# A change to a kernel

A Trainium2 kernel in Tile for eight cores. Each change is traced through the code before it is run; then its result is given, and at the end why.

## The inputs

From the reference program:

~~~python
kernel_name = 'mk_conv_attn_hybrid_d2_conv_nchw512_r4_565495'
~~~

The reference program's inputs, by name, type and shape, before any split over the cores:

~~~text
x: bfloat16 [8, 128, 16, 16]
L0_conv_wq: bfloat16 [64, 128]
L0_conv_bq: bfloat16 [64]
L0_conv_wk: bfloat16 [64, 128]
L0_conv_bk: bfloat16 [64]
L0_conv_wv: bfloat16 [128, 128]
L0_conv_wkm: bfloat16 [1, 128]
L0_conv_bkm: bfloat16 [1]
L0_conv_gamma: bfloat16 [1]
L1_attn_q_w: bfloat16 [128, 128]
L1_attn_q_b: bfloat16 [128]
L1_attn_k_w: bfloat16 [128, 128]
L1_attn_k_b: bfloat16 [128]
L1_attn_v_w: bfloat16 [128, 128]
L1_attn_v_b: bfloat16 [128]
L1_attn_out_w: bfloat16 [128, 128]
L1_attn_out_b: bfloat16 [128]
L1_ffn_router_w: bfloat16 [128, 8]
L1_ffn_w1: bfloat16 [8, 128, 256]
L1_ffn_w2: bfloat16 [8, 256, 128]
L1_ffn_w3: bfloat16 [8, 128, 256]
~~~

## The kernel

This version passes the check below.

~~~python
import math
from concourse import bass, mybir
from concourse.libnrt import (
    PhysicalAddress,
    get_dma_mask_from_physical,
    logical_to_physical_core_id,
)
BF = mybir.dt.bfloat16
F32 = mybir.dt.float32
ALU = mybir.AluOpType
ACT = mybir.ActivationFunctionType
AX = mybir.AxisListType
ENG = mybir.EngineType
ORDER = """
mtmm/P/0/22 mt/D xo0/A umm/P/1/5 gmm0/P/2 xtr0/P/3 u/D g0/D xte0/A sim0/P/4/5 xo1/A wvtr/P/5 gmm1/P/6/2 gamc/D
xtr1/P/7 nmax0/D wvT/A xte1/D g1/D exp0/A vm00/P/0 vm10/P/1 ve00/A sim1/P/2 rs0/D ptr0/P/3 vm01/P/5 nmax1/D
ve10/A awtr/P/7/1 pte0/D vm11/P/6/3 ve01/D exp1/A av0/P/4 aob0/P/0/2 aob1/P/3 ve11/A x10/D ptr1/P/1 rwm/P/2
rs1/D pte1/A bn0/D x1T0/P/5 rwc/D awT/A ag0/D av1/P/4 pw0/G x11/D bn1/D tbl/A x1T1/P/6/4 xn0/D ag1/D ltr0/P/1/2
pw1/G lte0/D qkv0/P/2/6 xn1/D k0/A q0/A ltr1/P/7/4 lte1/A v0/D prB0/D qkv1/P/4/3 k1/A den0/P/1 sB0/P/7 q1/A
rdm0/D rdr0/D eB0/A prA1/D rx0/G v1/D sA1/P/2/5 TB0/D rbm0/P/1 prB1/D eA1/A num0/P/7 rbe0/D sB1/P/4/1 TA1/G
att0/D den1/P/2/1 eB1/A ao0/P aoT0/P rdm1/D x20/D xf0/A rdr1/D bm0/D lg0/P/1 rx1/G TB1/D rbm1/P/7 m80/D ah0/D
dl0/D num1/P/2 pv0/G rbe1/D mk0/D att1/D th0/A yn0/D aoT1/P ao1/P cm0/D ytr0/P/4/1 xf1/D cbA0/P/0 x21/D xt0/A
lg1/P/5 bm1/D cbB0/P/7 csA0/A m81/D gp00/P/1 ah1/D dl1/D xsB0/D gp20/P/2 pv1/G sg00/A gp10/P/6 gp30/P/3 mk1/D
sg20/A xsA0/D up30/P/4 up20/P/0 yn1/D th1/A up10/P/7 sg10/A cm1/D hb20/D ytr1/P/1 up00/P/5 ue10/A cbA1/P/2
cbB1/P/6 xt1/D sg30/A hb00/D dn20/P/0 gp01/P/1 ue30/A hb10/D gp11/P/7 dn00/P/0 xsA1/D sg01/A dn10/P/0 gp21/P/3
sg11/A hb30/D up11/P/5 xsB1/D sg21/A up01/P/4 gp31/P/1 ue01/A dn30/P/0 hb11/D up21/P/2/1 sg31/A up31/P/7 fi0/D
dn11/P/3 hb01/D ue21/A hb31/D dn01/P/3 hb21/D dn31/P/3 dn21/P/3 fi1/D
"""
def input_shard_spec():
    return {}
def kernel(tc, ins, outs):
    nc = tc.nc
    out = outs[0]
    x = ins["x"].rearrange("b c h w -> c b (h w)")
    with (
        tc.tile_pool(name="const", bufs=1) as cp,
        tc.tile_pool(name="work", bufs=1) as wp,
        tc.tile_pool(name="psum", bufs=1, space=bass.MemoryType.PSUM) as pp,
    ):
        t = {}
        b = {}
        banks = [pp.tile([128, 512], F32, name=f"bank{i}") for i in range(8)]
        cur = [0, 0]
        def bank(name, dt=F32):
            tl = banks[cur[0]]
            for _ in range(cur[1]):
                nc.tensor.matmul(tl[:, 0:128], lhsT=t["zero"][:], rhs=t["zero"][:], start=True, stop=True)
            b[name] = tl if dt == F32 else tl[:].bitcast(dt)
            return b[name]
        def wt(shape, dt, name):
            t[name] = wp.tile(shape, dt, name=name)
            return t[name]
        def load(eng, name, shape, src, dt=BF):
            t[name] = cp.tile(shape, dt, name=name)
            eng.dma_start(out=t[name][:], in_=src)
            return t[name]
        xh = [cp.tile([128, 4, 256], BF, name=f"xh{i}") for i in range(2)]
        w_aps = {n: ins[f"L1_ffn_{n}"] for n in ("w1", "w2", "w3")}
        zero = t["zero"] = cp.tile([128, 128], BF, name="zero")
        ident = cp.tile([128, 128], BF, name="ident")
        identh = cp.tile([128, 128], BF, name="identh")
        identf = cp.tile([128, 128], F32, name="identf")
        blk = cp.tile([128, 128], BF, name="blk")
        wd = cp.tile([128, 8, 128], BF, name="wd")
        b3 = blk[:].rearrange("p (h d) -> p h d", d=16)
        ones = cp.tile([128, 128], BF, name="ones")
        obz = cp.tile([128, 128], BF, name="obz")
        onesf = cp.tile([128, 128], F32, name="onesf")
        mhalf = cp.tile([128, 1], F32, name="mhalf")
        eps5 = cp.tile([128, 1], F32, name="eps5")
        kpad = cp.tile([128, 352], BF, name="kpad")
        vpad = cp.tile([128, 352], BF, name="vpad")
        every = [cp.tile([128, 8, 128], BF, name=f"every{i}") for i in range(2)]
        abf = cp.tile([128, 3], F32, name="abf")
        rwf = cp.tile([128, 8], F32, name="rwf")
        aw, ab = {}, {}
        with tc.manual_schedule():
            wk = load(nc.sync, "wk", [64, 128], ins["L0_conv_wk"][:, :])
            wq = load(nc.gpsimd, "wq", [64, 128], ins["L0_conv_wq"][:, :])
            nc.sync.dma_start(out=xh[0][:], in_=x[:, 0:4, :])
            wkm = load(nc.gpsimd, "wkm", [128, 1], ins["L0_conv_wkm"].rearrange("o c -> c o"))
            bq = load(nc.sync, "bq", [64, 1], ins["L0_conv_bq"].rearrange("(p o) -> p o", o=1))
            nc.sync.dma_start(out=xh[1][:], in_=x[:, 4:8, :])
            wv = load(nc.sync, "wv", [128, 128], ins["L0_conv_wv"][:, :])
            gam = load(nc.sync, "gam", [128, 1], ins["L0_conv_gamma"][:].partition_broadcast(128))
            pid = nc.scalar.partition_id()
            nc.scalar.preload_act_table_set("exp_and_others")
            nc.vector.memset(ident[:], 1.0)
            nc.vector.memset(zero[:], 0.0)
            nc.vector.memset(blk[:], 1.0)
            nc.gpsimd.affine_select(out=ident[:], in_=ident[:], compare_op=ALU.is_equal, fill=0.0,
                                    base=0, pattern=[[-1, 128]], channel_multiplier=1)
            nc.gpsimd.affine_select(out=b3, in_=b3, compare_op=ALU.is_ge, fill=0.0, base=0,
                                    pattern=[[-16, 8], [0, 16]], channel_multiplier=1)
            nc.gpsimd.affine_select(out=b3, in_=b3, compare_op=ALU.is_ge, fill=0.0, base=15,
                                    pattern=[[16, 8], [0, 16]], channel_multiplier=-1)
            nc.vector.memset(ones[:], 1.0)
            nc.vector.memset(obz[:], 0.0)
            nc.vector.memset(mhalf[:], -0.5)
            nc.vector.memset(eps5[:], 1e-5)
            nc.vector.memset(kpad[:, 0:96], 0.0)
            nc.vector.memset(vpad[:, 0:96], 0.0)
            nc.vector.memset(onesf[:], 1.0 / 128)
            for i in range(2):
                nc.vector.memset(every[i][:], 0.0)
            nc.vector.tensor_copy(identf[:], ident[:])
            nc.vector.tensor_scalar_mul(identh[:], ident[:], 0.5)
            for n in ("q", "k", "v", "out"):
                aw[n] = load(nc.sync, f"{n}_w", [128, 128], ins[f"L1_attn_{n}_w"][:, :])
            for n in ("q", "k", "v"):
                ab[n] = load(nc.gpsimd, f"{n}_b", [128, 1], ins[f"L1_attn_{n}_b"].rearrange("(p o) -> p o", o=1))
            nc.gpsimd.dma_start(out=obz[0:1, :], in_=ins["L1_attn_out_b"].rearrange("(o p) -> o p", o=1))
            rw = load(nc.sync, "rw", [128, 8], ins["L1_ffn_router_w"][:, :])
            w1 = load(nc.sync, "w1", [128, 8, 256], w_aps["w1"].rearrange("e d f -> d e f"))
            w3 = load(nc.sync, "w3", [128, 8, 256], w_aps["w3"].rearrange("e d f -> d e f"))
            w2 = load(nc.sync, "w2", [128, 8, 2, 128], w_aps["w2"].rearrange("e (p j) d -> p e j d", j=2))
            for d in range(8):
                nc.gpsimd.tensor_scalar(wd[:, d, :], blk[:], math.cos(math.pi / 16 * d), 1.0, ALU.mult, ALU.mult)
            for i, n in enumerate(("q", "k", "v")):
                nc.gpsimd.tensor_copy(abf[:, i:i + 1], ab[n][:])
            nc.gpsimd.tensor_copy(rwf[:], rw[:])
            with tc.collective(replica_groups=[list(range(8))], shared_outs=[every[0][:], every[1][:]], sems=2) as cc:
                def cpy(e, dst, src):
                    if e == "A":
                        nc.scalar.copy(dst, src)
                    elif e == "D":
                        nc.vector.tensor_copy(dst, src)
                    else:
                        nc.gpsimd.tensor_copy(dst, src)
                def addb(e, dst, src, bias, relu=False):
                    if e == "A":
                        nc.scalar.activation(dst, src, ACT.Relu if relu else ACT.Identity, bias=bias)
                    elif relu:
                        nc.vector.tensor_scalar(dst, src, bias, 0.0, ALU.add, ALU.max)
                    else:
                        nc.vector.tensor_scalar_add(dst, src, bias)
                S = {}
                def step(fn):
                    S[fn.__name__] = fn
                    return fn
                mm = nc.tensor.matmul
                tr = nc.tensor.transpose
                vec = nc.vector
                def win(tl, r0, n):
                    a = tl[:, 32 * r0:32 * r0 + 128]
                    return bass.AP(a.tensor, a.offset, [a.ap[0], [32, n], [1, 128]])
                @step
                def mtmm(e):
                    ps = bank("mt")
                    mm(ps[:, 0:128], lhsT=wq[:], rhs=wk[:], start=True, stop=True)
                @step
                def umm(e):
                    mm(bank("u")[:, 0:1], lhsT=wk[:], rhs=bq[:], start=True, stop=True)
                @step
                def gamc(e):
                    cpy(e, wt([128, 1], F32, "gamf")[:], gam[:])
                @step
                def mt(e):
                    vec.tensor_scalar_mul(wt([128, 128], BF, "mt")[:], b["mt"][:, 0:128], 0.125)
                @step
                def u(e):
                    vec.scalar_tensor_tensor(wt([128, 1], F32, "u")[:], b["u"][:, 0:1], 0.125, wkm[:], ALU.mult, ALU.add)
                @step
                def wvtr(e):
                    tr(bank("wv", BF)[:, 0:128], wv[:], ident[:])
                @step
                def wvT(e):
                    nc.scalar.activation(wt([128, 128], BF, "wvT")[:], b["wv"][:, 0:128], ACT.Copy, scale=t["gamf"][:])
                @step
                def awtr(e):
                    ps = bank("aw", BF)
                    for i, n in enumerate(("q", "k", "v", "out")):
                        tr(ps[:, i * 128:(i + 1) * 128], aw[n][:], ident[:])
                @step
                def awT(e):
                    cpy(e, wt([128, 4, 128], BF, "awT")[:].rearrange("p a b -> p (a b)"), b["aw"][:, 0:512])
                @step
                def tbl(e):
                    nc.scalar.activation(wt([128, 1], F32, "dummy")[:], t["x11"][:, 0:1], ACT.Silu)
                @step
                def xo(e, h):
                    nc.scalar.copy(wt([128, 4, 32], BF, f"xo{h}")[:], xh[h][:, :, bass.ds(pid * 32, 32)])
                def xof(h):
                    return t[f"xo{h}"][:].rearrange("p b m -> p (b m)")
                @step
                def gmm(e, h):
                    mm(bank(f"g{h}")[:, 0:128], lhsT=t["mt"][:], rhs=xof(h), start=True, stop=True)
                @step
                def g(e, h):
                    addb(e, wt([128, 128], BF, f"g{h}")[:], b[f"g{h}"][:, 0:128], t["u"][:])
                @step
                def sim(e, h):
                    ps = bank(f"sim{h}")
                    for j in range(4):
                        mm(ps[32 * j:32 * j + 32, 0:256], lhsT=t[f"g{h}"][:, j * 32:(j + 1) * 32], rhs=xh[h][:, j, :],
                           start=True, stop=True)
                @step
                def nmax(e, h):
                    vec.tensor_reduce(wt([128, 1], F32, f"nmax{h}")[:], b[f"sim{h}"][:, 0:256], axis=AX.X, op=ALU.max, negate=True)
                @step
                def exp(e, h):
                    nc.scalar.activation(wt([128, 256], BF, f"P{h}")[:], b[f"sim{h}"][:, 0:256], ACT.Exp, bias=t[f"nmax{h}"][:],
                                         accum_out=wt([128, 1], F32, f"ssum{h}")[:])
                @step
                def rs(e, h):
                    vec.reciprocal(wt([128, 1], F32, f"rs{h}")[:], t[f"ssum{h}"][:])
                def vmm(p, h):
                    ps = bank(f"v{p}{h}")
                    for i in range(4):
                        j, hh = divmod(p * 4 + i, 2)
                        mm(ps[:, i * 128:(i + 1) * 128], lhsT=xh[h][:, j, hh * 128:(hh + 1) * 128], rhs=t["wvT"][:],
                           start=True, stop=True)
                def vev(e, p, h):
                    cpy(e, wt([128, 4, 128], BF, f"vT{p}{h}")[:].rearrange("p a o -> p (a o)"), b[f"v{p}{h}"][:])
                S["vm0"] = lambda e, h: vmm(0, h)
                S["vm1"] = lambda e, h: vmm(1, h)
                S["ve0"] = lambda e, h: vev(e, 0, h)
                S["ve1"] = lambda e, h: vev(e, 1, h)
                @step
                def xtr(e, h):
                    tr(bank(f"xt{h}", BF)[:, 0:128], xof(h), ident[:])
                @step
                def xte(e, h):
                    cpy(e, wt([128, 128], BF, f"xT{h}")[:], b[f"xt{h}"][:, 0:128])
                @step
                def ptr(e, h):
                    ps = bank(f"pt{h}", BF)
                    for i in range(2):
                        tr(ps[:, i * 128:(i + 1) * 128], t[f"P{h}"][:, i * 128:(i + 1) * 128], ident[:])
                @step
                def pte(e, h):
                    cpy(e, wt([128, 2, 128], BF, f"PT{h}")[:].rearrange("p a b -> p (a b)"), b[f"pt{h}"][:, 0:256])
                @step
                def av(e, h):
                    ps = bank(f"av{h}")
                    for j in range(4):
                        for i in range(2):
                            mm(ps[32 * j:32 * j + 32, 0:128], lhsT=t[f"PT{h}"][:, i, 32 * j:32 * j + 32],
                               rhs=t[f"vT{j // 2}{h}"][:, 2 * (j % 2) + i, :], start=(i == 0), stop=(i == 1))
                @step
                def x1(e, h):
                    vec.scalar_tensor_tensor(wt([128, 128], F32, f"x1{h}")[:], b[f"av{h}"][:, 0:128], t[f"rs{h}"][:], t[f"xT{h}"][:],
                                             ALU.mult, ALU.add)
                def bn(src, tag):
                    vec.bn_stats(wt([128, 6], F32, f"st{tag}")[:], src)
                def ag(tag):
                    vec.bn_aggr(wt([128, 2], F32, f"mv{tag}")[:], t[f"st{tag}"][:])
                def pw(tag):
                    ve = wt([128, 1], F32, f"ve{tag}")
                    nc.gpsimd.tensor_tensor(ve[:], t[f"mv{tag}"][:, 1:2], eps5[:], ALU.add)
                    nc.gpsimd.tensor_tensor(wt([128, 1], F32, f"rstd{tag}")[:], ve[:], mhalf[:], ALU.pow)
                def norm(dst, src, tag):
                    vec.tensor_scalar(dst, src, t[f"mv{tag}"][:, 0:1], t[f"rstd{tag}"][:], ALU.subtract, ALU.mult)
                S["bn"] = lambda e, h: bn(t[f"x1{h}"][:], f"a{h}")
                S["ag"] = lambda e, h: ag(f"a{h}")
                S["pw"] = lambda e, h: pw(f"a{h}")
                S["xn"] = lambda e, h: norm(wt([128, 128], BF, f"xn{h}")[:], t[f"x1{h}"][:], f"a{h}")
                S["bm"] = lambda e, h: bn(t[f"x2{h}"][:], f"b{h}")
                S["ah"] = lambda e, h: ag(f"b{h}")
                S["pv"] = lambda e, h: pw(f"b{h}")
                S["yn"] = lambda e, h: norm(wt([128, 128], BF, f"yn{h}")[:], t[f"x2{h}"][:], f"b{h}")
                @step
                def ltr(e, h):
                    tr(bank(f"l{h}", BF)[:, 0:128], t[f"xn{h}"][:], ident[:])
                @step
                def lte(e, h):
                    cpy(e, wt([128, 128], BF, f"lT{h}")[:], b[f"l{h}"][:, 0:128])
                @step
                def qkv(e, h):
                    ps = bank(f"qkv{h}")
                    for i in range(3):
                        mm(ps[:, i * 128:(i + 1) * 128], lhsT=t["awT"][:, i, :], rhs=t[f"lT{h}"][:], start=True, stop=True)
                @step
                def q(e, h):
                    addb(e, wt([128, 128], BF, f"q{h}")[:], b[f"qkv{h}"][:, 0:128], abf[:, 0:1], relu=True)
                @step
                def k(e, h):
                    addb(e, kpad[:, 96 + 128 * h:224 + 128 * h], b[f"qkv{h}"][:, 128:256], abf[:, 1:2], relu=True)
                @step
                def v(e, h):
                    addb(e, vpad[:, 96 + 128 * h:224 + 128 * h], b[f"qkv{h}"][:, 256:384], abf[:, 2:3])
                def first(grp, h):
                    return 4 if grp == "B" and h == 1 else 0
                def groups(h):
                    return "B" if h == 0 else "AB"
                def pr(e, grp, h):
                    dst = wt([128, 4, 128], BF, f"pr{grp}{h}")
                    qb = t[f"q{h}"][:].unsqueeze(1).to_broadcast([128, 4, 128])
                    (vec if e == "D" else nc.gpsimd).tensor_tensor(dst[:], qb, win(kpad, first(grp, h), 4), ALU.mult)
                def dist(grp, i):
                    return (7 if grp == "A" else 3) - i
                def smm(grp, h):
                    ps = bank(f"s{grp}{h}")
                    for i in range(4):
                        mm(ps[:, i * 128:(i + 1) * 128], lhsT=wd[:, dist(grp, i), :], rhs=t[f"pr{grp}{h}"][:, i, :],
                           start=True, stop=True)
                def src4(name, h, ps):
                    tl = t.get(f"{name}{h}")
                    return tl[:] if tl is not None else b[ps][:].rearrange("p (a c) -> p a c", c=128)
                def ev4(e, name, h, ps):
                    cpy(e, wt([128, 4, 128], BF, f"{name}{h}")[:].rearrange("p a c -> p (a c)"), b[ps][:])
                def tmul(e, grp, h):
                    (vec if e == "D" else nc.gpsimd).tensor_tensor(wt([128, 4, 128], BF, f"T{grp}{h}")[:], src4(f"e{grp}", h, f"s{grp}{h}"),
                                      win(vpad, first(grp, h), 4), ALU.mult)
                for grp in "AB":
                    S["pr" + grp] = lambda e, h, grp=grp: pr(e, grp, h)
                    S["s" + grp] = lambda e, h, grp=grp: smm(grp, h)
                    S["T" + grp] = lambda e, h, grp=grp: tmul(e, grp, h)
                    S["e" + grp] = lambda e, h, grp=grp: ev4(e, f"e{grp}", h, f"s{grp}{h}")
                @step
                def den(e, h):
                    ps = bank(f"den{h}")
                    todo = [(grp, i) for grp in groups(h) for i in range(4)]
                    for n, (grp, i) in enumerate(todo):
                        mm(ps[:, 0:8], lhsT=t[f"pr{grp}{h}"][:, i, :], rhs=wd[:, dist(grp, i), ::16],
                           start=(n == 0), stop=(n == len(todo) - 1))
                @step
                def rdm(e, h):
                    vec.tensor_scalar_max(wt([128, 8], F32, f"dm{h}")[:], b[f"den{h}"][:, 0:8], 1e-6)
                @step
                def rdr(e, h):
                    vec.reciprocal(wt([128, 8], F32, f"rd{h}")[:], t[f"dm{h}"][:])
                @step
                def rx(e, h):
                    cpy(e, wt([128, 128], F32, f"rx{h}")[:].rearrange("p (a c) -> p a c", c=16),
                                          t[f"rd{h}"][:].unsqueeze(2).to_broadcast([128, 8, 16]))
                @step
                def rbm(e, h):
                    mm(bank(f"rb{h}")[:, 0:128], lhsT=t[f"rx{h}"][:], rhs=identf[:], start=True, stop=True)
                @step
                def rbe(e, h):
                    cpy(e, wt([128, 128], F32, f"rb{h}")[:], b[f"rb{h}"][:, 0:128])
                @step
                def num(e, h):
                    ps = bank(f"num{h}")
                    todo = [(grp, i) for grp in groups(h)[::-1] for i in range(4)]
                    if h == 1:
                        todo = [(grp, i) for grp in NUM_ORDER for i in range(4)]
                    for n, (grp, i) in enumerate(todo):
                        mm(ps[:, 0:128], lhsT=ident[:], rhs=t[f"T{grp}{h}"][:, i, :], start=(n == 0), stop=(n == len(todo) - 1))
                @step
                def att(e, h):
                    vec.tensor_tensor(wt([128, 128], BF, f"att{h}")[:], b[f"num{h}"][:, 0:128], t[f"rb{h}"][:], ALU.mult)
                @step
                def aob(e, h):
                    mm(bank(f"ao{h}")[:, 0:128], lhsT=ones[:], rhs=obz[:], start=True, stop=False)
                @step
                def ao(e, h):
                    mm(b[f"ao{h}"][:, 0:128], lhsT=t[f"att{h}"][:], rhs=t["awT"][:, 3, :], start=False, stop=True)
                @step
                def x2(e, h):
                    vec.tensor_tensor(wt([128, 128], F32, f"x2{h}")[:], b[f"ao{h}"][:, 0:128], t[f"x1{h}"][:], ALU.add)
                @step
                def rwm(e):
                    mm(bank("rwm")[:, 0:8], lhsT=onesf[:], rhs=rwf[:], start=True, stop=True)
                @step
                def rwc(e):
                    rc = wt([128, 16], F32, "rwc")
                    vec.tensor_tensor(rc[:, 8:16], rwf[:], b["rwm"][:, 0:8], ALU.subtract)
                    vec.tensor_scalar_mul(rc[:, 0:8], rc[:, 8:16], 0.5)
                @step
                def x1T(e, h):
                    ps = bank(f"x1T{h}")
                    mm(ps[:, 0:128], lhsT=t[f"x1{h}"][:], rhs=identf[:], start=True, stop=False)
                    mm(ps[:, 0:128], lhsT=obz[:], rhs=ones[:], start=False, stop=False)
                @step
                def aoT(e, h):
                    ps = b[f"x1T{h}"]
                    mm(ps[:, 0:128], lhsT=t["awT"][:, 3, :], rhs=t[f"att{h}"][:], start=False, stop=True)
                @step
                def xf(e, h):
                    cpy(e, wt([128, 128], F32, f"x2Tf{h}")[:], b[f"x1T{h}"][:, 0:128])
                @step
                def lg(e, h):
                    mm(bank(f"lg{h}")[:, 0:16], lhsT=t[f"x2Tf{h}"][:], rhs=t["rwc"][:], start=True, stop=True)
                @step
                def m8(e, h):
                    vec.max(wt([128, 8], F32, f"m8{h}")[:], b[f"lg{h}"][:, 0:8])
                @step
                def mk(e, h):
                    vec.tensor_scalar(wt([128, 8], F32, f"mk{h}")[:], b[f"lg{h}"][:, 0:8], t[f"m8{h}"][:, 1:2], None, ALU.is_ge)
                @step
                def dl(e, h):
                    m = t[f"m8{h}"]
                    vec.tensor_scalar(wt([128, 8], F32, f"dl{h}")[:], b[f"lg{h}"][:, 8:16], m[:, 0:1], m[:, 1:2],
                                      ALU.subtract, ALU.subtract)
                @step
                def th(e, h):
                    nc.scalar.activation(wt([128, 8], F32, f"th{h}")[:], t[f"dl{h}"][:], ACT.Tanh, scale=t[f"rstdb{h}"][:])
                @step
                def cm(e, h):
                    vec.scalar_tensor_tensor(wt([128, 8], BF, f"cm{h}")[:], t[f"th{h}"][:], 1.0, t[f"mk{h}"][:], ALU.add, ALU.mult)
                @step
                def ytr(e, h):
                    tr(bank(f"yt{h}", BF)[:, 0:128], t[f"yn{h}"][:], ident[:])
                @step
                def xt(e, h):
                    cpy(e, wt([128, 128], BF, f"x2T{h}")[:], b[f"yt{h}"][:, 0:128])
                def cbm(grp, h):
                    ps = bank(f"cb{grp}{h}")
                    for i in range(4):
                        n = "AB".index(grp) * 4 + i
                        mm(ps[:, i * 128:(i + 1) * 128], lhsT=t[f"cm{h}"][:, n:n + 1].to_broadcast([128, 128]), rhs=identh[:],
                           start=True, stop=True)
                def xs(e, h, grp, src):
                    x2b = t[f"x2T{h}"][:].unsqueeze(1).to_broadcast([128, 4, 128])
                    (vec if e == "D" else nc.gpsimd).tensor_tensor(wt([128, 4, 128], BF, f"xs{grp}{h}")[:], src, x2b, ALU.mult)
                S["cbA"] = lambda e, h: cbm("A", h)
                S["cbB"] = lambda e, h: cbm("B", h)
                for grp in "AB":
                    S["cs" + grp] = lambda e, h, grp=grp: ev4(e, f"cs{grp}", h, f"cb{grp}{h}")
                    S["xs" + grp] = lambda e, h, grp=grp: xs(e, h, grp, src4(f"cs{grp}", h, f"cb{grp}{h}"))
                def gp(p, h):
                    ps = bank(f"gp{p}{h}")
                    for i in range(2):
                        for j in range(2):
                            mm(ps[:, (2 * i + j) * 128:(2 * i + j + 1) * 128], lhsT=w1[:, 2 * p + i, j::2], rhs=t[f"x2T{h}"][:],
                               start=True, stop=True)
                def sg(p, h):
                    nc.scalar.activation(wt([128, 512], BF, f"sg{p}{h}")[:], b[f"gp{p}{h}"][:], ACT.Silu)
                def up(p, h):
                    ps = bank(f"up{p}{h}")
                    for i in range(2):
                        for j in range(2):
                            n = 2 * p + i
                            mm(ps[:, (2 * i + j) * 128:(2 * i + j + 1) * 128], lhsT=w3[:, n, j::2],
                               rhs=t[f"xs{'AB'[n // 4]}{h}"][:, n % 4, :], start=True, stop=True)
                def hb(e, p, h):
                    sg4 = t[f"sg{p}{h}"][:].rearrange("p (a c) -> p a c", c=128)
                    dst = wt([128, 512], BF, f"hb{p}{h}")[:].rearrange("p (a c) -> p a c", c=128)
                    (vec if e == "D" else nc.gpsimd).tensor_tensor(dst, src4(f"ue{p}", h, f"up{p}{h}"), sg4, ALU.mult)
                left = {0: 4, 1: 4}
                def dn(p, h):
                    if left[h] == 4:
                        bank(f"y{h}")
                    left[h] -= 1
                    for i in range(2):
                        for j in range(2):
                            mm(b[f"y{h}"][:, 0:128], lhsT=w2[:, 2 * p + i, j, :],
                               rhs=t[f"hb{p}{h}"][:, (2 * i + j) * 128:(2 * i + j + 1) * 128],
                               start=(left[h] == 3 and i == 0 and j == 0), stop=(left[h] == 0 and i == 1 and j == 1))
                for p in range(4):
                    S[f"gp{p}"] = lambda e, h, p=p: gp(p, h)
                    S[f"sg{p}"] = lambda e, h, p=p: sg(p, h)
                    S[f"up{p}"] = lambda e, h, p=p: up(p, h)
                    S[f"hb{p}"] = lambda e, h, p=p: hb(e, p, h)
                    S[f"ue{p}"] = lambda e, h, p=p: ev4(e, f"ue{p}", h, f"up{p}{h}")
                    S[f"dn{p}"] = lambda e, h, p=p: dn(p, h)
                @step
                def fi(e, h):
                    vec.tensor_tensor(wt([128, 128], BF, f"mine{h}")[:], b[f"y{h}"][:, 0:128], t[f"x2Tf{h}"][:], ALU.add)
                    if h == 0:
                        gather(0)
                        store(0, [("G", 0, 4)])
                def gather(h):
                    recv = cc.sems[h]
                    for arm in tc.SwitchCoreId([ENG.Pool]):
                        rank = arm.logical % 8
                        base = arm.logical - rank
                        def phys(r):
                            return logical_to_physical_core_id(base + r, arm.node_id_4)
                        if rank == 0:
                            cc.wait_entry_barrier(synchronizes=[every[h][:]])
                            n = sum(bin(get_dma_mask_from_physical(phys(r), phys(0))).count("1") for r in range(1, 8))
                            cc.wait_inc(recv, n, acquire=[every[h][:]])
                        else:
                            pa = PhysicalAddress.from_phys(phys(0), node_id=arm.node_id_4)
                            cc.remote_dma(every[h][:, rank, :], t[f"mine{h}"][:], remote_sem=recv, pid=pa.pnc,
                                          routing_id=pa.rid,
                                          dma_engine_mask=get_dma_mask_from_physical(arm.pa.phys, pa.phys))
                od = out.rearrange("b c h w -> c b (h w)")
                def store(h, engs):
                    fin = wt([128, 4, 256], BF, f"fin{h}")
                    f4 = fin[:].rearrange("p b (r m) -> p b r m", r=8)
                    nc.gpsimd.tensor_copy(f4[:, :, 0, :], t[f"mine{h}"][:].rearrange("p (b m) -> p b m", b=4))
                    ev = every[h][:].rearrange("p r (b m) -> p b r m", b=4)
                    for e, b0, b1 in engs:
                        cpy(e, f4[:, b0:b1, 1:8, :], ev[:, b0:b1, 1:8, :])
                    nc.sync.dma_start(out=od[:, 4 * h:4 * h + 4, :], in_=fin[:])
                steps = []
                for tok in ORDER.split():
                    name, e, bk, w = (tok.split("/") + ["0", "0"])[:4]
                    steps.append((name, e, int(bk), int(w)))
                seq = [s[0] for s in steps]
                NUM_ORDER = sorted("AB", key=lambda grp: seq.index(f"T{grp}1"))
                for name, e, bk, w in steps:
                    cur[:] = bk, w
                    if name in S:
                        S[name](e)
                    else:
                        S[name[:-1]](e, int(name[-1]))
                gather(1)
                store(1, [("D", 0, 3), ("A", 3, 4)])
~~~

## The check

Each version is built for the chip and then run in the instruction-level simulator with its race detector on. The run must end, and the outputs must be finite and agree with the reference within bounds. A version can fail by a data race, a semaphore race, a deadlock, NaN or inf, wrong values, a read of memory that it has not written, or a refusal by the build. The simulator fills memory that was never written with NaN and refuses most reads of bytes that still belong to an earlier tile. Tile gives a tile its slot at its first write; tiles of one tag take their slots in the order in which the code first writes them, while other ready work may be reordered; a deadlock over slots is found when the kernel is built.

## Change 1, to the kernel above

~~~diff
--- before.py
+++ after.py
@@ -12,19 +12,19 @@
 AX = mybir.AxisListType
 ENG = mybir.EngineType
 ORDER = """
-mtmm/P/0/22 mt/D xo0/A umm/P/1/5 gmm0/P/2 xtr0/P/3 u/D g0/D xte0/A sim0/P/4/5 xo1/A wvtr/P/5 gmm1/P/6/2 gamc/D
-xtr1/P/7 nmax0/D wvT/A xte1/D g1/D exp0/A vm00/P/0 vm10/P/1 ve00/A sim1/P/2 rs0/D ptr0/P/3 vm01/P/5 nmax1/D
-ve10/A awtr/P/7/1 pte0/D vm11/P/6/3 ve01/D exp1/A av0/P/4 aob0/P/0/2 aob1/P/3 ve11/A x10/D ptr1/P/1 rwm/P/2
-rs1/D pte1/A bn0/D x1T0/P/5 rwc/D awT/A ag0/D av1/P/4 pw0/G x11/D bn1/D tbl/A x1T1/P/6/4 xn0/D ag1/D ltr0/P/1/2
-pw1/G lte0/D qkv0/P/2/6 xn1/D k0/A q0/A ltr1/P/7/4 lte1/A v0/D prB0/D qkv1/P/4/3 k1/A den0/P/1 sB0/P/7 q1/A
-rdm0/D rdr0/D eB0/A prA1/D rx0/G v1/D sA1/P/2/5 TB0/D rbm0/P/1 prB1/D eA1/A num0/P/7 rbe0/D sB1/P/4/1 TA1/G
-att0/D den1/P/2/1 eB1/A ao0/P aoT0/P rdm1/D x20/D xf0/A rdr1/D bm0/D lg0/P/1 rx1/G TB1/D rbm1/P/7 m80/D ah0/D
-dl0/D num1/P/2 pv0/G rbe1/D mk0/D att1/D th0/A yn0/D aoT1/P ao1/P cm0/D ytr0/P/4/1 xf1/D cbA0/P/0 x21/D xt0/A
-lg1/P/5 bm1/D cbB0/P/7 csA0/A m81/D gp00/P/1 ah1/D dl1/D xsB0/D gp20/P/2 pv1/G sg00/A gp10/P/6 gp30/P/3 mk1/D
-sg20/A xsA0/D up30/P/4 up20/P/0 yn1/D th1/A up10/P/7 sg10/A cm1/D hb20/D ytr1/P/1 up00/P/5 ue10/A cbA1/P/2
-cbB1/P/6 xt1/D sg30/A hb00/D dn20/P/0 gp01/P/1 ue30/A hb10/D gp11/P/7 dn00/P/0 xsA1/D sg01/A dn10/P/0 gp21/P/3
-sg11/A hb30/D up11/P/5 xsB1/D sg21/A up01/P/4 gp31/P/1 ue01/A dn30/P/0 hb11/D up21/P/2/1 sg31/A up31/P/7 fi0/D
-dn11/P/3 hb01/D ue21/A hb31/D dn01/P/3 hb21/D dn31/P/3 dn21/P/3 fi1/D
+mtmm/P/0 umm/P/1 xo0/A mt/D xtr0/P/2 xo1/A u/D gmm0/P/3/2 wvtr/P/1 xte0/D g0/D sim0/P/3 gamc/D wvT/A xtr1/P/2
+gmm1/P/0 nmax0/D xte1/D vm10/P/4/1 g1/D ve10/D exp0/A vm00/P/2 rs0/D ptr0/P/3 pte0/D sim1/P/0 ve00/A av0/P/2
+aob1/P/3 vm01/P/4 nmax1/D exp1/A vm11/P/0 ptr1/P/1 x10/D ve01/A rwm/P/2 rs1/D bn0/D ag0/D ve11/A pte1/D
+aob0/P/5 awtr/P/6 av1/P/1/1 pw0/G rwc/D xn0/D awT/A ltr0/P/6 x11/D lte0/D bn1/D ag1/D qkv0/P/2/7 x1T1/P/6 q0/A
+k0/A pw1/G prB0/D v0/A x1T0/P/1 den0/P/0/3 xn1/D rdm0/D ltr1/P/2 lte1/A rdr0/D sB0/P/4 qkv1/P/2 rbm0/P/0 TB0/D
+num0/P/4 q1/A rbe0/A prA1/D att0/D k1/A sA1/P/0 ao0/P prB1/D aoT0/P den1/P/4/2 x20/D bm0/D sB1/P/7 rdm1/D v1/A
+eA1/A TA1/D xf0/A lg0/P/0/1 ah0/D eB1/A rdr1/D TB1/D rbm1/P/7 m80/D tbl/A rbe1/D pv0/G dl0/D yn0/D num1/P/4
+th0/A mk0/D ytr0/P/7/2 att1/D xt0/D ao1/P aoT1/P cm0/D x21/D gp30/P/7 cb0/P/4 xf1/A gp00/P/6 sg30/A lg1/P/3
+gp20/P/7 bm1/D ah1/D xsB0/D xsA0/D gp10/P/4 pv1/G up30/P/0 up00/P/1 up20/P/5 m81/D sg00/A sg20/A dl1/D th1/A
+yn1/D mk1/D cm1/D ytr1/P/7 up10/P/3 ue30/A xt1/D sg10/A hb30/G cb1/P/6 gp01/P/7 hb00/D ue20/A xsA1/D sg01/A
+xsB1/D gp21/P/4 gp11/P/1 sg11/A hb10/D up01/P/5 up21/P/6 up11/P/7 sg21/A dn00/P/0 hb20/G gp31/P/1 dn20/P/0
+dn10/P/0 dn30/P/0 hb01/D hb21/D ue11/A hb11/D sg31/A up31/P/6 dn11/P/1 dn01/P/1 fi0/D dn21/P/1 hb31/D dn31/P/1
+fi1/D
 """
 def input_shard_spec():
     return {}
@@ -58,7 +58,6 @@
         w_aps = {n: ins[f"L1_ffn_{n}"] for n in ("w1", "w2", "w3")}
         zero = t["zero"] = cp.tile([128, 128], BF, name="zero")
         ident = cp.tile([128, 128], BF, name="ident")
-        identh = cp.tile([128, 128], BF, name="identh")
         identf = cp.tile([128, 128], F32, name="identf")
         blk = cp.tile([128, 128], BF, name="blk")
         wd = cp.tile([128, 8, 128], BF, name="wd")
@@ -75,9 +74,9 @@
         rwf = cp.tile([128, 8], F32, name="rwf")
         aw, ab = {}, {}
         with tc.manual_schedule():
+            nc.sync.dma_start(out=xh[0][:], in_=x[:, 0:4, :])
+            wq = load(nc.gpsimd, "wq", [64, 128], ins["L0_conv_wq"][:, :])
             wk = load(nc.sync, "wk", [64, 128], ins["L0_conv_wk"][:, :])
-            wq = load(nc.gpsimd, "wq", [64, 128], ins["L0_conv_wq"][:, :])
-            nc.sync.dma_start(out=xh[0][:], in_=x[:, 0:4, :])
             wkm = load(nc.gpsimd, "wkm", [128, 1], ins["L0_conv_wkm"].rearrange("o c -> c o"))
             bq = load(nc.sync, "bq", [64, 1], ins["L0_conv_bq"].rearrange("(p o) -> p o", o=1))
             nc.sync.dma_start(out=xh[1][:], in_=x[:, 4:8, :])
@@ -104,7 +103,6 @@
             for i in range(2):
                 nc.vector.memset(every[i][:], 0.0)
             nc.vector.tensor_copy(identf[:], ident[:])
-            nc.vector.tensor_scalar_mul(identh[:], ident[:], 0.5)
             for n in ("q", "k", "v", "out"):
                 aw[n] = load(nc.sync, f"{n}_w", [128, 128], ins[f"L1_attn_{n}_w"][:, :])
             for n in ("q", "k", "v"):
@@ -319,17 +317,14 @@
                     vec.tensor_scalar_max(wt([128, 8], F32, f"dm{h}")[:], b[f"den{h}"][:, 0:8], 1e-6)
                 @step
                 def rdr(e, h):
-                    vec.reciprocal(wt([128, 8], F32, f"rd{h}")[:], t[f"dm{h}"][:])
-                @step
-                def rx(e, h):
-                    cpy(e, wt([128, 128], F32, f"rx{h}")[:].rearrange("p (a c) -> p a c", c=16),
-                                          t[f"rd{h}"][:].unsqueeze(2).to_broadcast([128, 8, 16]))
+                    vec.reciprocal(wt([128, 128], BF, f"rd{h}")[:].rearrange("p (a c) -> p a c", c=16),
+                                   t[f"dm{h}"][:].unsqueeze(2).to_broadcast([128, 8, 16]))
                 @step
                 def rbm(e, h):
-                    mm(bank(f"rb{h}")[:, 0:128], lhsT=t[f"rx{h}"][:], rhs=identf[:], start=True, stop=True)
+                    tr(bank(f"rb{h}", BF)[:, 0:128], t[f"rd{h}"][:], ident[:])
                 @step
                 def rbe(e, h):
-                    cpy(e, wt([128, 128], F32, f"rb{h}")[:], b[f"rb{h}"][:, 0:128])
+                    cpy(e, wt([128, 128], BF, f"rb{h}")[:], b[f"rb{h}"][:, 0:128])
                 @step
                 def num(e, h):
                     ps = bank(f"num{h}")
@@ -378,7 +373,8 @@
                     vec.max(wt([128, 8], F32, f"m8{h}")[:], b[f"lg{h}"][:, 0:8])
                 @step
                 def mk(e, h):
-                    vec.tensor_scalar(wt([128, 8], F32, f"mk{h}")[:], b[f"lg{h}"][:, 0:8], t[f"m8{h}"][:, 1:2], None, ALU.is_ge)
+                    vec.tensor_scalar(wt([128, 8], F32, f"mk{h}")[:], b[f"lg{h}"][:, 0:8], t[f"m8{h}"][:, 1:2], 0.5,
+                                      ALU.is_ge, ALU.mult)
                 @step
                 def dl(e, h):
                     m = t[f"m8{h}"]
@@ -396,20 +392,18 @@
                 @step
                 def xt(e, h):
                     cpy(e, wt([128, 128], BF, f"x2T{h}")[:], b[f"yt{h}"][:, 0:128])
-                def cbm(grp, h):
-                    ps = bank(f"cb{grp}{h}")
-                    for i in range(4):
-                        n = "AB".index(grp) * 4 + i
-                        mm(ps[:, i * 128:(i + 1) * 128], lhsT=t[f"cm{h}"][:, n:n + 1].to_broadcast([128, 128]), rhs=identh[:],
-                           start=True, stop=True)
-                def xs(e, h, grp, src):
+                @step
+                def cb(e, h):
+                    ps = bank(f"cb{h}", BF)
+                    for n in range(8):
+                        tr(ps[:, n * 128:(n + 1) * 128], t[f"cm{h}"][:, n:n + 1].to_broadcast([128, 128]), ident[:])
+                def xs(grp, h):
                     x2b = t[f"x2T{h}"][:].unsqueeze(1).to_broadcast([128, 4, 128])
-                    (vec if e == "D" else nc.gpsimd).tensor_tensor(wt([128, 4, 128], BF, f"xs{grp}{h}")[:], src, x2b, ALU.mult)
-                S["cbA"] = lambda e, h: cbm("A", h)
-                S["cbB"] = lambda e, h: cbm("B", h)
+                    n = "AB".index(grp) * 512
+                    src = b[f"cb{h}"][:, n:n + 512].rearrange("p (a c) -> p a c", c=128)
+                    vec.tensor_tensor(wt([128, 4, 128], BF, f"xs{grp}{h}")[:], src, x2b, ALU.mult)
                 for grp in "AB":
-                    S["cs" + grp] = lambda e, h, grp=grp: ev4(e, f"cs{grp}", h, f"cb{grp}{h}")
-                    S["xs" + grp] = lambda e, h, grp=grp: xs(e, h, grp, src4(f"cs{grp}", h, f"cb{grp}{h}"))
+                    S["xs" + grp] = lambda e, h, grp=grp: xs(grp, h)
                 def gp(p, h):
                     ps = bank(f"gp{p}{h}")
                     for i in range(2):
~~~

### Trace

1. The diff, hunk by hunk.
   - `ORDER` is replaced. Banks, warm-up counts and engines change; `rx*`, `csA0`, `eB0`, `ue10`, `ue01`, `ue21` and `cbA*/cbB*` go; `cb0`, `cb1`, `ue20`, `ue11`, `hb30/G` and `hb20/G` come in.
   - `identh` and its multiply are removed.
   - The first loads are reordered: `xh[0]`, then `wq`, `wk`.
   - `rdr` writes a bf16 [128,128] tile from a broadcast input, and `rx` disappears.
   - `rbm` becomes a bf16 transpose, and `rb{h}` becomes bf16.
   - `mk` gains `0.5` and `ALU.mult`.
   - `cb` makes eight transposes into one bank, and `xs` reads that bank directly.

2. Does every token resolve? `cb0` is not in `S`, so `S[name[:-1]]` gives `cb` with h=0. `xsB0` resolves to `S["xsB"]`, called as `(e, h)`; its lambda calls `xs(grp, h)`, two arguments for two parameters. `mt`, `u`, `tbl`, `rwm`, `rwc` are in `S` whole. No token names `rx`, `csA` or `cbA`, and `identh` had only `cbm` as user.

3. Bank recycling, first stretch. A later writer listed before an earlier reader would destroy data.
   - Bank 0: `mtmm`, `mt`, `gmm1`, `g1`, `sim1`, `nmax1`/`exp1`, `vm11`, `ve11`, `den0`.
   - Bank 1: `umm`, `u`, `wvtr`, `wvT`, `ptr1`, `pte1`, `av1`, `x11`, `x1T0`.
   - Bank 2: `xtr0`, `xte0`, `xtr1`, `xte1`, `vm00`, `ve00`, `av0`, `x10`, `rwm`, `rwc`, `qkv0`.
   - Bank 3: `gmm0`, `g0`, `sim0`, `nmax0`/`exp0`, `ptr0`, `pte0`, `aob1`.
   - Bank 4: `vm10`, `ve10`, `vm01`, `ve01`, `sB0`.
   - Bank 6: `awtr`, `awT`, `ltr0`, `lte0`, `x1T1`.
   Each reader stands before the next writer. Warm-ups are issued inside `bank`, hence after those readers too.

4. Middle stretch.
   - Bank 2: `q0 k0 v0` read, then `ltr1`, `lte1`, `qkv1`, with `q1 k1 v1` before any reuse.
   - Bank 0: `rdm0`, `rbm0`, `rbe0`, `sA1`, `eA1`, `lg0`, then `m80`, `dl0`, `mk0` before `up30`.
   - Bank 4: `sB0`, `TB0`, `num0`, `att0`, `den1`, `rdm1`, `num1`, `att1`, `cb0`, `xsB0`/`xsA0`, `gp10`.
   - Bank 7: `sB1`, `eB1`, `rbm1`, `rbe1`, `ytr0`, `xt0`, `gp30`, `sg30`, `gp20`, `sg20`, `ytr1`, `xt1`, `gp01`.
   These hold as well.

5. Are the open accumulation groups disturbed? By the Trainium skill's PSUM page, a `first_mm` write clears a whole bank's bits on its quadrants, so a foreign start inside an open group would lose the partial sum. `aob1` opens bank 3; its next user is `lg1/P/3`, after `ao1` and `x21`. `aob0` holds bank 5 until `x20`, and `up20` comes later. `x1T1` holds bank 6 through `aoT1` and `xf1/A`, immediately ahead of `gp00/P/6`. `x1T0` holds bank 1 through `aoT0` and `xf0`; `up00/P/1` is much later. No intruder exists.

6. Last stretch. Bank 6: `sg00` reads, then `cb1`, `xsA1`, `xsB1`, `up21`, `hb21`, `up31`, `hb31`. Bank 1: `up00`, `hb00`, `gp11`, `sg11`, `gp31`, `sg31`, then `dn11` claims it for `y1`. Bank 0: `ue30` reads `up30`, then `dn00` claims it. Bank 3: `m81`, `dl1`, `mk1` read before `up10`, which `hb10` reads. Bank 5: `ue20` reads before `up01`. Bank 7: `sg01` reads before `up11`, which `ue11` reads. For h=0 the counter runs `dn00` left=3 (start), `dn20`, `dn10`, `dn30` left=0 (stop), followed by `fi0`. For h=1 it runs `dn11`, `dn01`, `dn21`, `dn31`, then `fi1`.

7. Does GpSimd now touch PSUM? `hb30/G` takes `src4("ue3", 0, "up30")`. If `t["ue30"]` were missing it would fall back to PSUM, which that engine cannot read. `ue30/A` precedes `hb30/G`, and `ue20/A` precedes `hb20/G`, so both get SBUF tiles. `sg30` and `sg20` exist by then. Without their `ue` copies, `hb00/D` and `hb10/D` read PSUM on VectorE, which is allowed.

8. Dataflow outside PSUM. `prB0` reads kpad columns 0..223: the memset covers 0..95 and `k0` covers 96..223. `prA1` reads the same span; `prB1` reads 128..351, after `k1`. `TB1` follows `v1`. `TA1/D` precedes `TB1/D`, so `NUM_ORDER` is A, B, and `num1` comes after both. `pv1` precedes `th1` and `yn1`; `xf1` precedes `lg1`; `xsB0` precedes `up30` and `up20`, and `xsA0` precedes `up00` and `up10`. Every dependency points backward in issue order, so no cycle between engines arises.

9. Reciprocal path. Input [128,8] broadcasts to [128,8,16] and the output view has the same shape. `tr` has bf16 input, identity and output view. The result is rd[token, head] moved to [channel, token], the same orientation as the old product with `identf`. `att` takes one PSUM input and one bf16 SBUF input. Does bf16 break the values? Rounding adds about 2^-9 relative, beside the bf16 rounding already in `att`; a near-tied router choice could move, but no printed line makes one certain. The reciprocal sums nothing, so the low-precision accumulation check has no evident target.

10. Factor 0.5. `mk` is now 0 or 0.5, so `cm` is (1+tanh)·0.5 on the selected experts. Previously `identh` supplied that half. A power of two leaves bf16 rounding unchanged, and `cm` has no other reader.

11. `cb`: for n=7 the slice is 896:1024 of the bf16 view of [128,512] fp32, exactly 2048 bytes, one bank. Each slice starts at 256·n bytes with unit step and 128 elements, so the skill's pairing rule for 2-byte transposes puts every element at its own address. Input column n repeated gives out[c,p]=cm[p,n], as the old matmul did. The eight transposes accumulate nothing, so clearing bits does no harm. `xs` reads 0:512 and 512:1024 as [128,4,128], matching `n % 4`, with one PSUM input.

12. Startup: `zero` is set on VectorE before the first warm-up at `gmm0`. The moved loads write separate tiles whose readers all come later. SBUF use shrinks.

13. The riskiest access is the step-0 column transposed into a full bf16 bank; `tr(ps[:, n * 128:(n + 1) * 128], ...)` stays in bounds and the readers match it. Residual risk is bf16 `rd` near a routing tie, or an unseen builder rule for a step-0 transpose operand. The forecast is a pass.

Verdict before the run: it passes the check (chance of passing: 86 in 100).

### Result

The version was refused by the build.

~~~text
ValueError: Not accumulating in float32! This might be a precision bug. Fix or silence `with nc.allow_low_precision(reason=...):`
~~~

## Trying a fix

The message says that an output is not float32 and names no instruction, so the line is inferred. Step 9 looked at the likely place and dismissed it. `rdr` now calls `vec.reciprocal` with a BF [128, 128] tile as output, where the version that passed wrote F32 [128, 8]; `rs` still writes F32. The other new lines fit less well: `mk` stays F32, `cb` and `rbm` transpose BF into BF banks as `xtr` always did, and BF results of copies and multiplies were built before. That the reciprocal sums nothing evidently does not exempt it. A repair can give the reciprocal an F32 output and still hand `rbm` a BF tile. A reciprocal into F32 [128, 8] inside `rdr`, followed by a broadcasting copy into `rd{h}`, does this; an F32 `rd{h}` would undo the BF transpose.

~~~diff
--- before.py
+++ after.py
@@ -318,6 +318,7 @@
                 @step
                 def rdr(e, h):
-                    vec.reciprocal(wt([128, 128], BF, f"rd{h}")[:].rearrange("p (a c) -> p a c", c=16),
-                                   t[f"dm{h}"][:].unsqueeze(2).to_broadcast([128, 8, 16]))
+                    vec.reciprocal(wt([128, 8], F32, f"rdf{h}")[:], t[f"dm{h}"][:])
+                    cpy(e, wt([128, 128], BF, f"rd{h}")[:].rearrange("p (a c) -> p a c", c=16),
+                        t[f"rdf{h}"][:].unsqueeze(2).to_broadcast([128, 8, 16]))
                 @step
                 def rbm(e, h):
~~~

The reciprocal regains the F32 form that passed before, and the rounding to BF moves to a `tensor_copy` of the kind the kernel already uses. The new tile adds 32 bytes per partition for each half, and both instructions stay on VectorE in order. What remains is what the refusal may have hidden: the transpose of a step-0 column in `cb`, the rounding of `rd{h}` near a routing tie, or another line behind the message. A pass is likely. Chance of passing: 85 in 100.

The patched version passed the check.

The pass confirms that the BF output of the `reciprocal` drew the refusal, and that `cb` and the BF `rd{h}` pass; the patched version was not run on a chip. The message says "Not accumulating in float32!" and does not mention an output. The patch cures the fault for the check: the divide writes F32 and a copy rounds. It gives up the single instruction in `rdr`; the BF transpose stays, and the `rx` step stays removed, though its broadcasting copy is back inside `rdr`, now with a BF result.

## Why change 1 failed

The deciding rule comes from the refusal together with the passing run: the builder refuses a `reciprocal` with a bf16 output unless low precision is declared, and accepts a copy that rounds the same values to bf16. Before the change `rdr` and `rs` both wrote `F32`, and the values of `rdr` went on through `rx` in `F32`, so no reciprocal met the rule. The rounding of `rd` itself was within the bounds.

On a chip. The build refuses this version, so no program exists and nothing reaches a chip.

The trace in hindsight. Step 9 went wrong. It looked at the right place and named the right check, then closed it with "The reciprocal sums nothing, so the low-precision accumulation check has no evident target." That reasoned from the word "accumulation" to what the builder tests, although no printed line says that the check covers sums only.

The printed diff showed the warning sign: the output of `vec.reciprocal` went from `F32` to `BF`, while both reciprocals in the passing kernel wrote `F32`, and no `allow_low_precision` stood around the new call. Step 13 then ranked the step-0 transpose and the bf16 rounding as the residual risks and left this one out: its "unseen builder rule" was meant for that transpose.

The step-0 transposes of step 11, the bf16 `rd` and the bank order of steps 3 to 6 also stand in the patched version, which passed, so none of them was a fault there.

To carry over. When a change turns the output of a VectorE `reciprocal` from fp32 into bf16, check that `nc.allow_low_precision` covers the call, or keep the output fp32 and round in a copy; the builder's "Not accumulating in float32" refusal can reach an operation that sums nothing.
